# A change to a kernel

A Trainium2 kernel in raw Bass. Each change is traced through the code before it is run; then its result is given, and at the end why.

## The inputs

From the reference program:

~~~python
kernel_name = 'mk_prb_d1_jaxref_r8_b80a78'
~~~

The reference program's inputs, by name, type and shape:

~~~text
L0_attn_x: float32 [2, 2048, 128]
L0_attn_W_spin: float32 [128, 128]
L0_attn_b_spin: float32 [128]
L0_attn_W_global: float32 [128, 128]
L0_attn_W_J: float32 [128, 128]
L0_attn_beta: float32 [1]
L0_ffn_Wg: float32 [16, 128]
L0_ffn_bg: float32 [16]
L0_ffn_Wgu: float32 [16, 128, 256]
L0_ffn_bgu: float32 [16, 256]
L0_ffn_Wd: float32 [16, 128, 128]
L0_ffn_bd: float32 [16, 128]
~~~

## The kernel

This version passes the check below. Parts that the changes do not touch are left out, as marked.

~~~python
from contextlib import ExitStack
import concourse.bass as bass
from concourse import mybir
F32 = mybir.dt.float32
F32R = mybir.dt.float32r
BF16 = mybir.dt.bfloat16
U32 = mybir.dt.uint32
I32 = mybir.dt.int32
ALU = mybir.AluOpType
ACT = mybir.ActivationFunctionType
AX = mybir.AxisListType
P = 128
# ... lines 13 to 15 left out
def build(nc, x, W_spin, b_spin, W_global, W_J, beta, Wg, bg, Wgu, bgu, Wd, bd, out):
    NB, N, D = x.shape
    NE, _, F2 = Wgu.shape
    F = F2 // 2
    assert D == P and F == P and N == 2048 and NB == 2 and NE == 16
    TB = N // P
    NT = NB * TB
    CB = TB // 4
    NCH = NT // 4
    NSB = NCH
    STEPS = NSB * TB
    NSLOT_TILES = 2 * NT + NE
    NG = NSLOT_TILES // 4
    WC = F2 + D
    AC = D + NE
    SCALE = 1.0 / float(D) ** 0.5
# ... lines 32 to 34 left out
    MOE_AT = 5 * TB
    x_v = x.rearrange("b (p t) d -> b p t d", p=P)
    out_v = out.rearrange("b (p t) d -> b p t d", p=P)
    slots_x = nc.dram_tensor("slots_x", [NSLOT_TILES * P, D], F32, kind="Internal").ap()
    slots_y = nc.dram_tensor("slots_y", [NSLOT_TILES * P, D], F32, kind="Internal").ap()
    slots_x_v = slots_x.rearrange("(s p) d -> p s d", p=P)
    slots_y_v = slots_y.rearrange("(s p) d -> p s d", p=P)
    with ExitStack() as ctx:
        def sb(name, shape, dt=F32):
            return ctx.enter_context(nc.sbuf_tensor(name, shape, dt))
        def over(*groups):
            for group in groups[:-1]:
                with ExitStack() as turn:
                    yield [turn.enter_context(nc.sbuf_tensor(*t)) for t in group]
            yield [sb(*t) for t in groups[-1]]
# ... lines 50 to 56 stand in the diff
        (late,), (rows1,) = over((("late", [P, 2 * TB * D], F32),), (("rows1", [P, 2, TB, D], F32R),))
        rows = [sb("rows0", [P, 2, TB, D], F32R), rows1]
        gq = sb("gq", [P, 3, 2, 512], F32R)
        sl = sb("sl", [P, NT, AC])
        field, logit = sl[:, :, 0:D], sl[:, :, D:AC]
        (w3_st,), (ph,) = over((("w3_st", [P, 4, P], F32),), (("ph", [P, RING, 512], F32R),))
        (wg_f,), (pl,) = over((("wg_f", [NE, P], F32),), (("pl", [P, RING, 512], F32R),))
# ... lines 64 to 70 stand in the diff
        ident = sb("ident", [P, P])
        onesr = sb("onesr", [P, P], F32R)
        tri = sb("tri", [P, P], BF16)
        onesb = sb("onesb", [P, P], BF16)
# ... lines 75 to 78 left out
        AEh, AEl = sb("AEh", [P, NB, D + 2], F32R), sb("AEl", [P, NB, D], F32R)
# ... lines 80 to 83 left out
        stats = sb("stats", [P, NT, 6])
        mv = sb("mv", [P, NT, 2])
        rstd = sb("rstd", [P, NT])
        shift = sb("shift", [P, NT])
        epsc = sb("epsc", [P, 1])
        xsum = sb("xsum", [P, NB, CB + 1])
        mx4 = sb("mx4", [P, 4, 4])
        rden = sb("rden", [P, 4])
        w_slot = sb("w_slot", [P, NG, 4])
        warm = sb("warm", [P, 1])
        iot = sb("iot", [P, NSLOT_TILES], I32)
        mk = sb("mk", [P, 8, NT])
        w12 = sb("w12", [P, 2, NT])
        posu = sb("posu", [P, 2, NT], U32)
# ... lines 98 to 104 stand in the diff
        bufs = [late[:, 512 * k:512 * k + 512] for k in range(8)]
        KEY, OH1, OH2, TOT, INC, RANK = (w.rearrange("p (t e) -> p t e", t=NT) for w in bufs[0:6])
        MASK = bufs[6].rearrange("p (e t) -> p e t", e=NE)
        count_of = bufs[5][0:1, 0:NSLOT_TILES]
        small = bufs[7][:, 0:5 * NE].rearrange("p (k e) -> p k e", e=NE)
        rev, j128 = bufs[7][:, 5 * NE:6 * NE], bufs[7][:, 6 * NE:6 * NE + NT]
        def slot_hl(k):
            return tuple(w[:, k].rearrange("p (a b) -> p a b", a=4) for w in (ph, pl))
        slotT = [slot_hl(0), slot_hl(1)]
# ... lines 114 to 117 left out
        MX = PS[:, 4:6]
        O = PS[:, 6:8]
        T = MX
        ld_x = [sem(f"ld_x{c}") for c in range(NCH)]
        ld_w, ld_g, ld_o = sem("ld_w"), sem("ld_g"), sem("ld_o")
        ld_b, ld_e, ld_e0 = sem("ld_b"), sem("ld_e"), sem("ld_e0")
        consts, route_consts, zeroed = sem("consts"), sem("route_consts"), sem("zeroed")
        dchain = sem("dchain")
        dev_in, dev_out, rstd_ready = sem("dev_in"), sem("dev_out"), sem("rstd_ready")
        xn_ready = [sem("xn_ready0"), sem("xn_ready1")]
        folded, turned_w, w_out = sem("folded"), sem("turned_w"), sem("w_out")
        w_cut, bend_fill, bend_out = sem("w_cut"), sem("bend_fill"), sem("bend_out")
        h_fill, h_out, h_cut = sem("h_fill"), sem("h_out"), sem("h_cut")
        row_h, row_l = [sem("row_h0"), sem("row_h1")], [sem("row_l0"), sem("row_l1")]
        s_fill, s_hi, s_lo = sem("s_fill"), sem("s_hi"), sem("s_lo")
        exp_done, pv_done = sem("exp_done"), sem("pv_done")
        mx_fill, mx_free = sem("mx_fill"), sem("mx_free")
        nmz_ready, cr_done = sem("nmz_ready"), sem("cr_done")
        e_fill, e_free = sem("e_fill"), sem("e_free")
        mean_ready, grow_ready = sem("mean_ready"), sem("grow_ready")
        o_hi, o_lo = sem("o_hi"), sem("o_lo")
        tanh_ready = sem("tanh_ready")
        wfold, w_row, w_hi, w_lo = sem("wfold"), sem("w_row"), sem("w_hi"), sem("w_lo")
        b_one, bd_hi, bd_lo, wbd_clear, wbd_in = sem("b_one"), sem("bd_hi"), sem("bd_lo"), sem("wbd_clear"), sem("wbd_in")
        dlt, exp_dlt = sem("dlt"), sem("exp_dlt")
        oh_ready, routed, eid_ready, route_done = sem("oh_ready"), sem("routed"), sem("eid_ready"), sem("route_done")
        scat = [sem("scat0"), sem("scat1")]
        weights_in, w_kept, ones_in = sem("weights_in"), sem("w_kept"), sem("ones_in")
        route_dve, route_pool = sem("route_dve"), sem("route_pool")
        xg_in = [sem("xg_in0"), sem("xg_in1")]
        y_out = [sem("y_out0"), sem("y_out1")]
        t_fill, t_hi, t_lo = sem("t_fill"), sem("t_hi"), sem("t_lo")
# ... lines 150 to 157 stand in the diff
        GLOBAL_AT = {11: 0, 13: 1}
        COUNT_AT = {17: 0, 19: 1}
        def field_at(i):
            k, r = divmod(i - 24, TB)
            return (k, r // 2) if k >= 0 and r in (0, 2) and k not in (4, 7) else None
        def query_at(i):
            return i // TB + 2 if i % TB == 12 and i // TB + 2 < NSB else None
        s_order = [("T", 0), ("T", 1), ("T", 2), ("G", 0), ("T", 3), ("G", 1)]
        e_order = [("S", 0, h) for h in range(8)]
        for i in range(STEPS):
            if i == MOE_AT:
                e_order += [("F", 4, 0), ("F", 4, 1)]
            s_order.append(("X", i))
            if i in TURN_AT:
                s_order.append(("T", TURN_AT[i]))
# ... lines 173 to 178 left out
            if i in COUNT_AT:
                e_order.append(("R", COUNT_AT[i]))
            if field_at(i):
                e_order.append(("F", *field_at(i)))
# ... lines 183 to 190 stand in the diff
            return range(-(-4 * j // 3), -(-4 * (j + 1) // 3)) if j < 12 else ()
        def rows_fill(g):
            return g if isinstance(g, int) and g < 2 else 2 * g - 2
        def gated_fill(g):
            return g + NG if isinstance(g, int) and g >= NG - 2 else 2 * g + 3
        def bc(ap, shape, at):
            return ap.unsqueeze(at).broadcast_to(shape)
        def tiles4(ap):
            return ap.rearrange("p (a b) -> p a b", a=4)
        block = ctx.enter_context(nc.Block())
        @block.sync
        def _(sp):
            with nc.allow_non_contiguous_dma(reason="small vectors"):
                def load_x(c):
                    b, t = c // CB, 4 * (c % CB)
                    sp.dma_start(xn[:, 4 * c:4 * c + 4], x_v[b][:, t:t + 4]).then_inc(ld_x[c], 16)
                load_x(0)
                sp.dma_start(w3_st[:, 0], W_spin).then_inc(ld_w, 16)
                sp.dma_start(spinT[:, 0:1], b_spin.unsqueeze(1)).then_inc(ld_w, 16)
                sp.dma_start(w3_st[:, 1], W_J).then_inc(ld_w, 16)
                load_x(1)
                sp.dma_start(w3_st[0:NE, 3], Wg).then_inc(ld_g, 16)
                sp.dma_start(wg_f[:, 0:1], bg.unsqueeze(1)).then_inc(ld_g, 16)
                sp.dma_start(w3_st[:, 2], W_global).then_inc(ld_g, 16)
                load_x(2)
                load_x(3)
                sp.dma_start(betac[:], beta.partition_broadcast(P)).then_inc(ld_o, 16)
                for c in range(CB, NCH):
                    load_x(c)
                sp.dma_start(b_st[:, 0:F2], bgu).then_inc(ld_b, 16)
                sp.dma_start(b_st[:, F2:WC], bd).then_inc(ld_b, 16)
                sp.dma_start(w_f[:, :, 0:F2], Wgu.rearrange("e k n -> k e n")).then_inc(ld_e, 16)
                sp.dma_start(wgu0, Wgu[:, 0].partition_broadcast(P)).then_inc(ld_e0, 16)
                sp.dma_start(w_f[:, :, F2:WC], Wd.rearrange("e k n -> k e n")).then_inc(ld_e, 16)
# ... lines 225 to 231 stand in the diff
                sp.wait_ge(bd_hi, 1)
                sp.wait_ge(bd_lo, 1)
# ... lines 234 to 249 stand in the diff
                def results_out(g, u):
                    sp.wait_ge(y_ready, g - 1)
                    sp.dma_start(slots_y_v[:, bass.ds(4 * g - 8, 4)], xy[:, 2 + u]).then_inc(y_out[u], 16)
                rows_in(0, 0)
                rows_in(1, 1)
                with sp.Fori(1, NG // 2 - 1) as j:
                    for u in range(2):
                        rows_in(2 * j + u, u)
# ... lines 258 to 270 stand in the diff
        def _(pool):
            g = nc.gpsimd
            g.memset(ident[:], 0.0).then_inc(consts, 1)
            g.memset(epsc[:], EPS).then_inc(consts, 1)
            g.memset(bend[:, 0:1], 0.0).then_inc(consts, 1)
            pool.wait_ge(consts, 3)
            g.affine_select(out=ident[:], in_=ident[:], compare_op=ALU.not_equal, fill=1.0, base=0,
                            pattern=[[-1, P]], channel_multiplier=1).then_inc(consts, 1)
            g.memset(tri[:], 1.0).then_inc(consts, 1)
            pool.wait_ge(consts, 5)
            g.affine_select(out=tri[:], in_=tri[:], compare_op=ALU.is_gt, fill=0.0, base=0,
                            pattern=[[1, P]], channel_multiplier=-1).then_inc(consts, 1)
# ... lines 283 to 289 stand in the diff
            g.memset(AEh[0:1, :, D:D + 1].bitcast(F32), 1.0).then_inc(consts, 1)
            g.memset(wbd[:].bitcast(F32), 0.0).then_inc(wbd_clear, 1)
            def rows_hi(c):
                g.tensor_copy(rows[c // CB][:, 0, 4 * (c % CB):4 * (c % CB) + 4], xn[:, 4 * c:4 * c + 4]).then_inc(row_h[c // CB], 1)
            def rows_lo(c):
                b, t = c // CB, 4 * (c % CB)
                g.tensor_tensor(rows[b][:, 1, t:t + 4], xn[:, 4 * c:4 * c + 4], rows[b][:, 0, t:t + 4].bitcast(F32),
                                ALU.subtract).then_inc(row_l[b], 1)
            for c in range(CB):
                pool.wait_ge(xn_ready[0], c + 1)
                rows_hi(c)
# ... lines 301 to 304 left out
            for k in range(4):
                q = slice(k * NE // 4, (k + 1) * NE // 4)
                g.tensor_tensor(w_f[:, q, 0:F2], w_f[:, q, 0:F2], wgu0[:, q], ALU.subtract).then_inc(wfold, 1)
            pool.wait_ge(wfold, 4)
            g.memset(MASK, 1.0).then_inc(route_consts, 1)
            g.tensor_scalar(rev, iot[:, 0:NE], -1.0, float(NE), ALU.mult, ALU.add).then_inc(route_consts, 1)
            g.tensor_scalar(j128, iot[:, 0:NT], float(P), None, ALU.mult).then_inc(route_consts, 1)
# ... lines 312 to 314 left out
            for k in range(4):
                q = slice(k * NE // 4, (k + 1) * NE // 4)
                g.tensor_copy(wh[:, q], w_f[:, q]).then_inc(w_hi, 1)
                pool.wait_ge(w_hi, k + 1)
                g.tensor_tensor(wl[:, q], w_f[:, q], wh[:, q].bitcast(F32), ALU.subtract).then_inc(w_lo, 1)
            full, flat = [P, NT, NE], [P, NE, NT]
            for c in range(2):
                pool.wait_ge(route_dve, c + 1)
                g.tensor_tensor(KEY, KEY, bc(rev, full, 1), ALU.mult).then_inc(route_pool, 1)
            pool.wait_ge(route_dve, 3)
            g.tensor_tensor(ohb.rearrange("p (t e) -> p t e", t=NT), OH1, OH2, ALU.add).then_inc(oh_ready, 1)
            INC_E, TOT_E = (w.rearrange("p (e t) -> p e t", e=NE) for w in (bufs[4], bufs[3]))
            pool.wait_ge(route_dve, 4)
            g.tensor_tensor(INC_E, INC_E, TOT_E, ALU.subtract).then_inc(route_pool, 1)
            pool.wait_ge(route_dve, 5)
            pool.wait_ge(route_pool, 3)
            g.tensor_tensor(INC_E, INC_E, bc(small[:, 4], flat, 2), ALU.add).then_inc(route_pool, 1)
# ... lines 332 to 334 left out
            pool.wait_ge(zeroed, 16)
            pool.wait_ge(s_hi, s_no["T", NCH - 1] + 1)
            for c in range(2):
                if c:
                    pool.wait_ge(route_done, 1)
                    for k in range(CB, NCH):
                        t = 4 * (k - CB)
                        pool.wait_ge(row_h[1], k - CB + 1)
                        g.tensor_tensor(rows[1][:, 1, t:t + 4, 1:D], xn[:, TB + t:TB + t + 4, 1:D],
                                        rows[1][:, 0, t:t + 4, 1:D].bitcast(F32), ALU.subtract)
                    g.memset(rows[1][:, 0, :, 0:1].bitcast(F32), 1.0)
                    g.memset(rows[1][:, 1, :, 0:1].bitcast(F32), 0.0).then_inc(row_l[1], 1)
                    pool.wait_ge(scat[0], 16 * NT)
# ... lines 348 to 350 left out
                for t in range(NT):
                    pool.indirect_dma_start(slots_x, bass.IndirectOffsetOnAxis(ap=posu[:, c, t:t + 1], axis=0),
                                            xn[:, t], None).then_inc(scat[c], 16)
            def weights_out(n):
                u = n % 2
                pool.wait_ge(xg_in[u], 16 * (n // 2 + 1))
                g.tensor_copy(w_slot[:, n], xy[:, u, :, 0]).then_inc(w_kept, 1)
                pool.wait_ge(w_kept, n + 1)
                g.memset(xy[:, u, :, 0], 1.0).then_inc(ones_in, 1)
            weights_out(0)
# ... lines 361 to 387 stand in the diff
            def three(o, ah, al, bh, bl, start=True, stop=True):
                mm(o, ah, bh, start=start, stop=False)
                mm(o, ah, bl, start=False, stop=False)
# ... lines 391 to 396 left out
            def e_bank(*use):
                n = e_no[use]
# ... lines 399 to 401 left out
            def mx_bank(k, q):
                n = mx_no(k, q)
                if n >= 2:
                    before, use = divmod(n - 2, 17)
                    if use == 16:
                        pe.wait_ge(cr_done, before + 1)
# ... lines 408 to 410 left out
            pe.wait_ge(consts, 4)
# ... lines 412 to 416 left out
            turn(O[:, 0, 2 * P:3 * P], w3_st[:, 2], ident[:]).then_inc(turned_w, 1)
            mm(O[:, 1, 0:P], w3_st[:, 1], spinT[:], start=True, stop=True).then_inc(bend_fill, 1)
            def turn_tokens(c):
                o = s_bank("T", c)
                pe.wait_ge(xn_ready[c // CB], c % CB + 1)
# ... lines 422 to 424 left out
            def queries(k):
                o = s_bank("G", k)
                b, c = k // CB, k % CB
                pe.wait_ge(s_lo, s_no["T", k] + 1)
# ... lines 429 to 452 left out
            def spins_and_logits(b, h):
                o = e_bank("S", b, h)
                pe.wait_ge(s_lo, s_no["T", CB * b + h // 2] + 1)
# ... lines 456 to 459 left out
                m.then_inc(e_fill, 1)
            pe.wait_ge(w_cut, 1)
            for c in range(CB):
                pe.wait_ge(s_hi, s_no["T", c] + 1)
                if c == 2:
                    queries(1)
                for a in range(4):
                    maxima(0, 4 * c + a, a, c)
                    if a % 2:
# ... lines 469 to 474 stand in the diff
                o = s_bank("X", i)
                if j == 0:
                    pe.wait_ge(cr_done, k + 1)
                    if b and k == CB:
                        pe.wait_ge(s_lo, s_no["T", NCH - 1] + 1)
                three(o, xT[b][:, 0, j * P:(j + 1) * P], xT[b][:, 1, j * P:(j + 1) * P],
                      gq[:, k % 3, 0], gq[:, k % 3, 1]).then_inc(s_fill, 1)
            def values(i):
                k, j = divmod(i, TB)
                b = k // CB
                if j == 0 and k >= 2:
                    pe.wait_ge(o_lo, k - 1)
                if j == 0 and k in (5, 6):
                    pe.wait_ge(y_ready, NG)
                if k == 0 and j % 4 == 0:
                    pe.wait_ge(row_l[0], j // 4 + 1)
                if k == CB and j == 0:
                    pe.wait_ge(row_l[1], 1)
                pe.wait_ge(s_lo, s_no["X", i] + 1)
                m = three(O[:, k % 2], rows[b][:, 0, j], rows[b][:, 1, j], ph[:, i % RING], pl[:, i % RING],
                          start=j == 0, stop=j == TB - 1)
                m.then_inc(pv_done, 1)
            def global_row(b):
                o = e_bank("M", b)
                pe.wait_ge(mean_ready, b + 1)
                mm(o[:, 0:P], mean_bc[:], Cg[:], start=True, stop=True).then_inc(e_fill, 1)
            def count_pairs(k):
                o = e_bank("R", k)
                pe.wait_ge(oh_ready, 1)
                mm(o, (onesb, tri)[k][:], ohb, start=True, stop=True).then_inc(e_fill, 1)
            def fields(k, h):
                o = e_bank("F", k, h)
                b = k // CB
                pe.wait_ge(o_lo, k + 1)
                pe.wait_ge(grow_ready, b + 1)
                for a in range(2):
                    w, q = D + 2, slice((2 * h + a) * P, (2 * h + a + 1) * P)
                    mm(o[:, a * w:(a + 1) * w], oTh[:, q], AEh[:, b], start=True, stop=False)
                    mm(o[:, a * w:(a + 1) * w], oTl[:, q], AEh[:, b], start=False, stop=False)
                    m = mm(o[:, a * w:a * w + D], oTh[:, q], AEl[:, b], start=False, stop=True)
                m.then_inc(e_fill, 1)
            def step(i):
                k, j = divmod(i, TB)
# ... lines 518 to 522 left out
                if k + 1 < NSB:
                    for q in maxima_at(j):
                        maxima(k + 1, q, q // 4, q % 4)
                    if j == 13:
# ... lines 527 to 532 stand in the diff
                    global_row(GLOBAL_AT[i])
                if i in COUNT_AT:
                    count_pairs(COUNT_AT[i])
                if field_at(i):
                    fields(*field_at(i))
            for i in range(MOE_AT):
                step(i)
            wh2, wl2, wbd2 = (w[:].rearrange("p e n -> p (e n)") for w in (wh, wl, wbd))
            def experts_of(g, table, top):
                _, columns = nc.values_load_multi_w_load_instructions(
# ... lines 543 to 553 stand in the diff
                    cols = bass.ds(e, F2)
                    m = three(PS[:, 2 * u + a // 2, (a % 2) * F2:(a % 2 + 1) * F2], xh[:, a], xl[:, a], wh2[:, cols], wl2[:, cols])
                m.then_inc(gu_done, 1)
            def turn_gated(g, u, bank):
                pe.wait_ge(ga_ready, g + 1)
                for a in range(4):
                    m = turn(T[:, bank, a * P:(a + 1) * P], gu_sb[:, u, 1, a * P:(a + 1) * P], ident[:])
                m.then_inc(t_fill, 1)
            def down(u, at_w, at_b):
                gh, gl = gatedT[u]
                for a in range(4):
                    cols = bass.ds(at_w[a] + F2, D)
                    o = O[:, u, a * P:(a + 1) * P]
                    mm(o, onesr[:], wbd2[:, bass.ds(at_b[a], D)], start=True, stop=False)
                    m = three(o, gh[:, a], gl[:, a], wh2[:, cols], wl2[:, cols], start=False)
                m.then_inc(y_done, 1)
            TOP_W, TOP_B = (NE - 1) * WC, (NE - 1) * D
            def expert_step(g, u, rows=True, results=True):
                columns = experts_of(g, 0, TOP_W)
                if results:
                    down_w, down_b = experts_of(g - 2, 0, TOP_W), experts_of(g - 2, 1, TOP_B)
                pe.wait_ge(t_lo, rows_fill(g) + 1)
                if rows:
                    turn_slots(1 - u, 0, g + 2)
                gate_up(u, columns)
                turn_gated(g - 1, 1 - u, 1 if rows else 0)
# ... lines 580 to 596 stand in the diff
            expert_step(2, 0)
            expert_step(3, 1)
            with pe.Fori(2, NG // 2 - 1) as j:
                expert_step(2 * j, 0)
                expert_step(2 * j + 1, 1)
            expert_step(NG - 2, 0)
            expert_step(NG - 1, 1, rows=False)
            at_w, at_b = experts_of(NG - 2, 0, TOP_W), experts_of(NG - 2, 1, TOP_B)
            pe.wait_ge(t_lo, gated_fill(NG - 2) + 1)
            down(0, at_w, at_b)
            turn_gated(NG - 1, 1, 1)
            at_w, at_b = experts_of(NG - 1, 0, TOP_W), experts_of(NG - 1, 1, TOP_B)
            pe.wait_ge(t_lo, gated_fill(NG - 1) + 1)
            down(1, at_w, at_b)
            pe.wait_ge(up_ready, NG)
            for i in range(MOE_AT, STEPS):
# ... lines 613 to 615 left out
            fields(7, 0)
            fields(7, 1)
        @block.scalar
        def _(act):
            A = nc.scalar.activation
            def deviation(c):
                act.wait_ge(dev_in, c + 1)
                A(rstd[:, 4 * c:4 * c + 4], mv[:, 4 * c:4 * c + 4, 1], ACT.Sqrt, bias=epsc[:]).then_inc(dev_out, 1)
            def normalise(c):
# ... lines 625 to 627 left out
                ins.then_inc(xn_ready[c // CB], 1)
            def tokens_hi(c):
                n, b = s_no["T", c], c // CB
                act.wait_ge(s_fill, n + 1)
                A(xT[b][:, 0, 512 * (c % CB):512 * (c % CB) + 512], S[:, n % 3], ACT.Identity,
                  accum_out=xsum[:, b, c % CB:c % CB + 1]).then_inc(s_hi, 1)
            def queries_hi(k):
                n = s_no["G", k]
                act.wait_ge(s_fill, n + 1)
                A(gq[:, k % 3, 0], S[:, n % 3], ACT.Copy).then_inc(s_hi, 1)
            def spins_out(b, h):
                act.wait_ge(e_fill, e_no["S", b, h] + 1)
                t = b * TB + 2 * h
                A(sl[:, t:t + 2], E[:, 0:2 * AC].rearrange("p (a n) -> p a n", a=2), ACT.Copy).then_inc(e_free, 1)
            act.wait_ge(consts, 3)
# ... lines 643 to 647 left out
            A(wglT[:], O[:, 0, 2 * P:3 * P], ACT.Copy).then_inc(w_out, 1)
            act.wait_ge(bend_fill, 1)
            A(bend[:, 1:P], O[:, 1, 1:P], ACT.Copy, scale=SCALE).then_inc(bend_out, 1)
# ... lines 651 to 657 left out
            A(Cg[:], O[:, 1, 2 * P:3 * P], ACT.Copy).then_inc(h_out, 1)
# ... lines 659 to 663 left out
            A(RGh[:], O[:, 0, 0:AC], ACT.Copy).then_inc(w_out, 1)
# ... lines 665 to 684 left out
            A(warm[:], epsc[:], ACT.Exp)
            def exponent(i):
                n = s_no["X", i]
                act.wait_ge(s_fill, n + 1)
                A(S[:, n % 3], S[:, n % 3], ACT.Exp).then_inc(exp_done, 1)
            def prob_hi(i):
                n = s_no["X", i]
                if i >= RING:
                    act.wait_ge(pv_done, i - RING + 1)
                act.wait_ge(exp_done, i + 1)
                A(ph[:, i % RING], S[:, n % 3], ACT.Copy).then_inc(s_hi, 1)
            def shift_in(k):
                n = mx_no(k, 16)
                act.wait_ge(mx_fill, n + 1)
                A(gq[0:1, k % 3, 0], MX[0:1, n % 2], ACT.Copy).then_inc(cr_done, 1)
            def values_hi(k):
                if k == 0:
# ... lines 702 to 707 stand in the diff
                    act.wait_ge(ld_o, 16)
                A(field[:, 4 * k:4 * k + 4], field[:, 4 * k:4 * k + 4], ACT.Tanh, scale=betac[:]).then_inc(tanh_ready, 1)
            def step(i):
                k, j = divmod(i, TB)
# ... lines 712 to 717 left out
                if j == 13 and k + 1 < NSB:
                    shift_in(k + 1)
                if i in SPIN_AT:
                    spins_out(*SPIN_AT[i])
                if j == 2 and k and k != 5:
# ... lines 723 to 728 stand in the diff
                if 34 <= i < 38:
                    if i == 34:
                        act.wait_ge(route_done, 1)
                    c = i - 34
                    A(rows[1][:, 0, 4 * c:4 * c + 4, 1:D], xn[:, TB + 4 * c:TB + 4 * c + 4, 1:D], ACT.Copy).then_inc(row_h[1], 1)
            shift_in(0)
# ... lines 735 to 745 stand in the diff
                act.wait_ge(t_fill, n + 1)
                A(gatedT[u][0], tiles4(T[:, bank]), ACT.Copy).then_inc(t_hi, 1)
            def sigmoid_half(g, u):
                act.wait_ge(gate_ready, g + 1)
                if not (isinstance(g, int) and g == 0):
                    act.wait_ge(ga_ready, g)
                A(th[:], gu_sb[:, u, 0], ACT.Tanh, scale=ALPHA).then_inc(th_ready, 1)
            def y_copy(g, u):
                act.wait_ge(y_done, g + 1)
                if g >= 2:
                    act.wait_ge(y_out[u], 16 * (g // 2))
# ... lines 757 to 765 stand in the diff
                u, more = n % 2, int(n + 1 < NG)
                if more:
                    rows_hi(2 * n, 0, n + 1, 1 - u)
# ... lines 769 to 772 left out
            y_copy(NG - 2, 0)
            gated_hi(2 * NG - 1, 1, NG - 1, 1)
            y_copy(NG - 1, 1)
            for i in range(MOE_AT, STEPS):
# ... lines 777 to 780 left out
        def _(dve):
            v = nc.vector
            count = [0]
            def link(ins):
                count[0] += 1
                ins.then_inc(dchain, 1)
                dve.wait_ge(dchain, count[0])
            def moments(c):
                dve.wait_ge(ld_x[c], 16)
# ... lines 790 to 802 left out
            def lo(use, dst, high):
                n = s_no[use]
                dve.wait_ge(s_hi, n + 1)
                v.tensor_tensor(dst, S[:, n % 3], high.bitcast(F32), ALU.subtract).then_inc(s_lo, 1)
# ... lines 807 to 820 left out
            def mean_step(b):
                dve.wait_ge(s_hi, s_no["T", CB * b + CB - 1] + 1)
                link(v.tensor_reduce(xsum[:, b, CB:CB + 1], xsum[:, b, 0:CB], AX.X, ALU.add))
                link(v.tensor_scalar(xsum[:, b, CB:CB + 1], xsum[:, b, CB:CB + 1], 1.0 / N, None, ALU.mult))
                v.tensor_scalar(mean_bc[:], ident[:], 0.0, xsum[:, b, CB:CB + 1], ALU.mult, ALU.add).then_inc(mean_ready, 1)
            def global_in(b):
                dve.wait_ge(e_fill, e_no["M", b] + 1)
                dve.wait_ge(w_cut, 1)
                v.tensor_tensor(grow[:, b], E[0:1, 0:P], brow[:], ALU.add).then_inc(e_free, 1)
                dve.wait_ge(e_free, e_no["M", b] + 1)
                link(v.tensor_copy(AEh[0:1, b, 0:D], grow[:, b]))
                v.tensor_tensor(AEl[0:1, b], grow[:, b], AEh[0:1, b, 0:D].bitcast(F32), ALU.subtract).then_inc(grow_ready, 1)
            def values_lo(k):
                dve.wait_ge(o_hi, k + 1)
                v.tensor_tensor(oTl[:], O[:, k % 2], oTh[:].bitcast(F32), ALU.subtract).then_inc(o_lo, 1)
            def combine(k, h):
                w = D + 2
                dve.wait_ge(e_fill, e_no["F", k, h] + 1)
                parts = E[:, 0:2 * w].rearrange("p (a n) -> p a n", a=2)
                link(v.reciprocal(rden[:, 2 * h:2 * h + 2], parts[:, :, D]))
                for a in range(2):
                    t = 4 * k + 2 * h + a
                    ins = v.scalar_tensor_tensor(out=field[:, t], in0=parts[:, a, 0:D], scalar=rden[:, 2 * h + a:2 * h + a + 1],
# ... lines 844 to 847 left out
            v.tensor_scalar(spinT[:, 1:P], w3_st[:, 0, 1:P], w3_st[:, 0, 0:1], None, ALU.subtract).then_inc(folded, 1)
            inverse(0)
            dve.wait_ge(ld_g, 48)
            v.tensor_scalar(wg_f[:, 1:P], w3_st[0:NE, 3, 1:P], w3_st[0:NE, 3, 0:1], None, ALU.subtract).then_inc(folded, 1)
# ... lines 852 to 859 left out
            v.tensor_tensor(Hl[:], O[:, 1, P:2 * P], Hh[:].bitcast(F32), ALU.subtract).then_inc(h_cut, 1)
# ... lines 861 to 865 left out
            for b in range(NB):
                ins = v.tensor_tensor(AEl[:, b], O[:, 0, 0:D], AEh[:, b, 0:D].bitcast(F32), ALU.subtract)
# ... lines 868 to 886 left out
            dve.wait_ge(consts, 13)
# ... lines 888 to 890 left out
            v.tensor_scalar(up_bias, up_bias, 1.0, None, ALU.add).then_inc(b_one, 1)
# ... lines 892 to 896 left out
            def route(piece):
                if piece == 0:
                    dve.wait_ge(e_free, e_no["S", 1, 7] + 1)
                    dve.wait_ge(route_consts, 4)
                    link(v.tensor_reduce(mk[:, 0], logit, AX.X, ALU.max))
                    v.tensor_tensor(KEY, logit, bc(mk[:, 0], full, 2), ALU.is_equal).then_inc(route_dve, 1)
# ... lines 903 to 907 left out
                elif piece == 2:
                    link(v.tensor_reduce(mk[:, 2], logit, AX.X, ALU.max))
                    v.tensor_tensor(KEY, logit, bc(mk[:, 2], full, 2), ALU.is_equal).then_inc(route_dve, 1)
                    v.tensor_tensor(mk[:, 4], mk[:, 2], mk[:, 0], ALU.subtract).then_inc(dlt, 1)
                elif piece == 3:
                    dve.wait_ge(route_pool, 2)
                    link(v.tensor_reduce(mk[:, 3], KEY, AX.X, ALU.max))
                    v.tensor_tensor(OH2, KEY, bc(mk[:, 3], full, 2), ALU.is_equal).then_inc(route_dve, 1)
# ... lines 916 to 920 left out
                elif piece == 5:
                    dve.wait_ge(e_fill, e_no["R", 0] + 1)
                    v.tensor_copy(TOT_E, E.rearrange("p (t e) -> p e t", t=NT)).then_inc(e_free, 1)
                    dve.wait_ge(e_free, e_no["R", 0] + 1)
                    link(v.tensor_tensor_scan(INC_F, bufs[6], TOT_F, 0.0, ALU.mult, ALU.add))
                    v.tensor_copy(small[:, 0], INC_E[:, :, NT - 1]).then_inc(route_dve, 1)
# ... lines 927 to 930 left out
                elif piece == 7:
                    link(v.memset(small[:, 2], 1.0))
                    link(v.tensor_tensor_scan(ends[:], small[:, 2], small[:, 1], 0.0, ALU.mult, ALU.add))
                    link(v.tensor_tensor(small[:, 3], ends[:], small[:, 1], ALU.subtract))
                    v.tensor_scalar(small[:, 4], small[:, 3], float(P), None, ALU.mult).then_inc(route_dve, 1)
                elif piece == 8:
                    dve.wait_ge(e_fill, e_no["R", 1] + 1)
                    dve.wait_ge(route_pool, 4)
                    v.tensor_tensor(RANK, E.rearrange("p (t e) -> p t e", t=NT), INC_E.rearrange("p e t -> p t e"),
                                    ALU.add).then_inc(e_free, 1)
                    dve.wait_ge(e_free, e_no["R", 1] + 1)
                    v.tensor_copy(small[:, 0], small[:, 1]).then_inc(route_dve, 1)
                elif piece in (9, 10):
                    c = piece - 9
                    dve.wait_ge(route_pool, 5 + c)
                    link(v.tensor_reduce(mk[:, 6], (KEY, TOT)[c], AX.X, ALU.add))
                    v.tensor_copy(posu[:, c], mk[:, 6]).then_inc(routed, 1)
                    dve.wait_ge(routed, c + 1)
                elif piece == 11:
                    link(v.tensor_tensor(at_or_after, bc(iot[0:1, :], size, 2), bc(ends[0:1, 0:NE - 1], size, 1), ALU.is_ge))
                elif piece == 12:
                    link(v.tensor_reduce(count_of, at_or_after, AX.X, ALU.add))
                    v.tensor_scalar(eid[:, 0], count_of, float(WC), None, ALU.mult)
                    v.tensor_scalar(eid[:, 1], count_of, float(D), None, ALU.mult).then_inc(eid_ready, 1)
                    dve.wait_ge(eid_ready, 1)
                    v.tensor_copy(small[:, 0], small[:, 1]).then_inc(route_done, 1)
# ... lines 957 to 971 stand in the diff
                        queries_lo(query_at(i - 1))
                if k + 1 < NSB:
                    for q in maxima_at(j):
# ... lines 975 to 985 left out
                if i == 12:
                    mean_step(1)
                if i == 13:
# ... lines 989 to 994 stand in the diff
            dve.wait_ge(bd_hi, 1)
            v.tensor_tensor(bd_hl[1], b_st[:, F2:WC], bd_hl[0].bitcast(F32), ALU.subtract).then_inc(bd_lo, 1)
# ... lines 997 to 1002 stand in the diff
                t3 = PS[:, 2 * u:2 * u + 2].rearrange("p b (a f s) -> p (b a) f s", a=2, s=2)
                gate, up = (gu_sb[:, u, s].rearrange("p (a f) -> p a f", a=4) for s in range(2))
                v.tensor_scalar(gate, t3[:, :, :, 0], LIMIT, 0.5, ALU.min, ALU.mult).then_inc(gate_ready, 1)
                v.tensor_scalar(up, t3[:, :, :, 1], 1.0 - LIMIT, 1.0 + LIMIT, ALU.max, ALU.min).then_inc(up_ready, 1)
            def gated(g, u):
                dve.wait_ge(th_ready, g + 1)
# ... lines 1009 to 1027 stand in the diff
                expert_step(2 * j, 0)
                expert_step(2 * j + 1, 1)
            expert_step(NG - 2, 0)
            expert_step(NG - 1, 1, rows=False)
            gated(NG - 1, 1)
            slot_lo(2 * NG - 1, 1, gatedT[1])
            for i in range(MOE_AT, STEPS):
                step(i)
            prob_lo(STEPS - 1)
# ... lines 1037 to 1044 stand in the diff
    import numpy as _np
    import concourse.bacc as _bacc
    from concourse import mybir as _mybir
    from concourse.bass_utils import run_bass_kernel_spmd as _run
# ... lines 1049 to 1059 left out
~~~

## The check

Each version is built for the chip and then run in the instruction-level simulator with its race detector on. The run must end, and the outputs must be finite and agree with the reference within bounds. A version can fail by a data race, a semaphore race, a deadlock, NaN or inf, wrong values, a read of memory that it has not written, or a refusal by the build. The simulator fills memory that was never written with NaN and refuses most reads of bytes that still belong to an earlier tile.

## Change 1, to the kernel above

~~~diff
--- before.py
+++ after.py
@@ -50,7 +50,7 @@
         def sem(name):
             return ctx.enter_context(nc.semaphore(name))
         xn = sb("xn", [P, NT, D])
-        (late_out,), (gu_sb, xy), (xT0,) = over((("late_out", [P, NSB - 2, 4, D], F32),),
+        (made, gy), (gu_sb, xy), (xT0,) = over((("made", [P, 6, 4, D], F32), ("gy", [P, 2, 4, D], F32)),
                                                 (("gu_sb", [P, 2, 2, 512], F32), ("xy", [P, 4, 4, D], F32)),
                                                 (("xT0", [P, 2, N], F32R),))
         xT = [xT0, sb("xT1", [P, 2, N], F32R)]
@@ -64,7 +64,7 @@
         wh = sb("wh", [P, NE, WC], F32R)
         (w_f,), (wl,) = over((("w_f", [P, NE, WC], F32),), (("wl", [P, NE, WC], F32R),))
         wbd = sb("wbd", [P, NE, D], F32R)
-        early_out = sb("early_out", [P, 2, 4, D])
+        xs = sb("xs", [P, 2, 4, D])
         oTh, oTl = sb("oTh", [P, 512], F32R), sb("oTl", [P, 512], F32R)
         nmz = sb("nmz", [P, 4, P])
         th = sb("th", [P, 512])
@@ -98,7 +98,7 @@
         ends = sb("ends", [P, NE])
         eid = sb("eid", [1, 2, NSLOT_TILES], I32)
         b_st = th[0:NE, 0:WC]
-        ohb = early_out[:, 1].rearrange("p a d -> p (a d)").bitcast(BF16)[:, 0:NT * NE]
+        ohb = xs[:, 1].rearrange("p a d -> p (a d)").bitcast(BF16)[:, 0:NT * NE]
         bd_hl = [oTh[0:NE, 0:D], oTl[0:NE, 0:D]]
         mean_bc = wglT
         wgu0 = late[:].rearrange("p (e n) -> p e n", e=NE)
@@ -150,8 +150,8 @@
         gu_done, y_done = sem("gu_done"), sem("y_done")
         gate_ready, up_ready, ga_ready = sem("gate_ready"), sem("up_ready"), sem("ga_ready")
         th_ready, au_ready, y_ready = sem("th_ready"), sem("au_ready"), sem("y_ready")
-        gat = [[sem(f"gat{c}{p}") for p in range(2)] for c in range(2)]
-        fin_ready = sem("fin_ready")
+        gat = [sem("gat0"), sem("gat1")]
+        x_added, both_added, fin_ready = sem("x_added"), sem("both_added"), sem("fin_ready")
         stored = [sem("stored0"), sem("stored1")]
         TURN_AT = {i: 4 + i for i in range(4)}
         SPIN_AT = {2 + h: (1, h) for h in range(8)}
@@ -183,8 +183,6 @@
         e_order += [("F", 7, 0), ("F", 7, 1)]
         s_no = {u: n for n, u in enumerate(s_order)}
         e_no = {u: n for n, u in enumerate(e_order)}
-        def out_tokens(k):
-            return early_out[:, k] if k < 2 else late_out[:, k - 2]
         def mx_no(k, q):
             return k * 17 + q
         def maxima_at(j):
@@ -225,7 +223,7 @@
                 sp.wait_ge(consts, 10)
                 sp.dma_start(
                     slots_x.rearrange("(p r) d -> p (r d)", p=P).rearrange("p (a n) -> p a n", n=4 * D),
-                    bc(early_out[:, 0].rearrange("p a d -> p (a d)"), [P, NSLOT_TILES // 4, 4 * D], 1)).then_inc(zeroed, 16)
+                    bc(xs[:, 0].rearrange("p a d -> p (a d)"), [P, NSLOT_TILES // 4, 4 * D], 1)).then_inc(zeroed, 16)
                 sp.wait_ge(b_one, 1)
                 sp.wait_ge(wfold, 4)
                 sp.dma_start(w_f[0:1, :, 0:F2], b_st[:, 0:F2]).then_inc(w_row, 16)
@@ -234,16 +232,20 @@
                 sp.wait_ge(wbd_clear, 1)
                 sp.dma_start(wbd[0:1].bitcast(F32), bd_hl[0].bitcast(F32)).then_inc(wbd_in, 16)
                 sp.dma_start(wbd[1:2].bitcast(F32), bd_hl[1].bitcast(F32)).then_inc(wbd_in, 16)
+                def tokens_in(k):
+                    if k >= 2:
+                        sp.wait_ge(x_added, k - 1)
+                    sp.dma_start(xs[:, k % 2], x_v[k // CB][:, 4 * (k % CB):4 * (k % CB) + 4]).then_inc(ld_x[k], 16)
+                sp.wait_ge(zeroed, 16)
+                tokens_in(0)
+                sp.wait_ge(e_fill, e_no["R", 1] + 1)
+                for k in range(1, 5):
+                    tokens_in(k)
                 for c in range(2):
                     sp.wait_ge(scat[c], 16 * NT)
                 sp.wait_ge(s_fill, s_no["X", CB * TB - 1] + 1)
                 for u in range(2):
                     sp.dma_start(xy[:, u], slots_x_v[:, 4 * u:4 * u + 4]).then_inc(xg_in[u], 16)
-                def tokens_in(k):
-                    sp.dma_start(out_tokens(k), x_v[k // CB][:, 4 * (k % CB):4 * (k % CB) + 4]).then_inc(ld_x[k], 16)
-                sp.wait_ge(zeroed, 16)
-                tokens_in(0)
-                tokens_in(1)
                 def rows_in(g, u):
                     sp.wait_ge(t_fill, rows_fill(g) + 1)
                     sp.dma_start(xy[:, u], slots_x_v[:, bass.ds(4 * g + 8, 4)]).then_inc(xg_in[u], 16)
@@ -258,13 +260,13 @@
                         results_out(2 * j + u, u)
                 for g in range(NG - 2, NG + 2):
                     results_out(g, g % 2)
-                for u in range(2):
-                    sp.wait_ge(y_out[u], 16 * (NG // 2))
-                for k in range(2, NSB):
-                    tokens_in(k)
+                tokens_in(5)
+                tokens_in(6)
                 for k in range(NSB):
+                    if k == 4:
+                        tokens_in(7)
                     sp.wait_ge(fin_ready, k + 1)
-                    sp.dma_start(out_v[k // CB][:, 4 * (k % CB):4 * (k % CB) + 4], out_tokens(k)).then_inc(stored[k % 2], 16)
+                    sp.dma_start(out_v[k // CB][:, 4 * (k % CB):4 * (k % CB) + 4], made[:, k % 6]).then_inc(stored[k % 2], 16)
                 sp.wait_ge(stored[0], 16 * (NSB // 2))
                 sp.wait_ge(stored[1], 16 * (NSB // 2))
         @block.gpsimd
@@ -283,7 +285,7 @@
             g.memset(onesb[:], 1.0).then_inc(consts, 1)
             g.memset(onesr[:].bitcast(F32), 1.0).then_inc(consts, 1)
             g.iota(iot[:], [[1, NSLOT_TILES]], base=0, channel_multiplier=0).then_inc(consts, 1)
-            g.memset(early_out[:, 0], 0.0).then_inc(consts, 1)
+            g.memset(xs[:, 0], 0.0).then_inc(consts, 1)
             g.memset(nmz[:], 0.0).then_inc(consts, 1)
             g.memset(AEh[:, :, D:D + 2].bitcast(F32), 0.0).then_inc(consts, 1)
             pool.wait_ge(consts, 12)
@@ -361,27 +363,23 @@
             weights_out(1)
             for n in range(NG):
                 u = n % 2
+                if n + 2 < NG:
+                    weights_out(n + 2)
                 pool.wait_ge(up_ready, n + 1)
                 pool.wait_ge(gate_ready, n + 1)
                 g.tensor_tensor(gu_sb[:, u, 1], gu_sb[:, u, 1], gu_sb[:, u, 0], ALU.mult).then_inc(au_ready, 1)
-                if n + 2 < NG:
-                    weights_out(n + 2)
             pool.wait_ge(y_out[0], 16 * (NG // 2))
             pool.wait_ge(y_out[1], 16 * (NG // 2))
-            def gather(c, k):
-                if c == 0:
-                    pool.wait_ge(ld_x[k], 32)
-                else:
-                    pool.wait_ge(gat[0][k % 2], 64 * (k // 2 + 1))
-                for t in range(4):
-                    pool.indirect_dma_start(out_tokens(k)[:, t], None, slots_y,
-                                            bass.IndirectOffsetOnAxis(ap=posu[:, c, 4 * k + t:4 * k + t + 1], axis=0),
-                                            compute_op=ALU.add).then_inc(gat[c][k % 2], 16)
-            gather(0, 0)
             for k in range(NSB):
-                if k + 1 < NSB:
-                    gather(0, k + 1)
-                gather(1, k)
+                for c in range(2):
+                    if c and k >= 2:
+                        pool.wait_ge(both_added, k - 1)
+                    if c == 0 and k >= 6:
+                        pool.wait_ge(stored[k % 2], 16 * (k // 2 - 2))
+                    for t in range(4):
+                        pool.indirect_dma_start((made[:, k % 6], gy[:, k % 2])[c][:, t], None, slots_y,
+                                                bass.IndirectOffsetOnAxis(ap=posu[:, c, 4 * k + t:4 * k + t + 1], axis=0)
+                                                ).then_inc(gat[k % 2], 16)
         @block.tensor
         def _(pe):
             mm, turn = nc.tensor.matmul, nc.tensor.transpose
@@ -469,6 +467,11 @@
                         spins_and_logits(0, 2 * c + a // 2)
             pe.wait_ge(consts, 13)
             shift_row(0)
+            def turn_slots(u, bank, count):
+                pe.wait_ge(ones_in, count)
+                for a in range(4):
+                    m = turn(T[:, bank, a * P:(a + 1) * P], xy[:, u, a], ident[:])
+                m.then_inc(t_fill, 1)
             def score(i):
                 k, j = divmod(i, TB)
                 b = k // CB
@@ -527,6 +530,10 @@
                         shift_row(k + 1)
                 if i >= LAG and not MOE_AT <= i < MOE_AT + LAG:
                     values(i - LAG)
+                if i in (MOE_AT - 2, MOE_AT - 1):
+                    if i == MOE_AT - 2:
+                        pe.wait_ge(cr_done, MOE_AT // TB + 1)
+                    turn_slots(i % 2, i % 2, i % 2 + 1)
                 if i in SPIN_AT:
                     spins_and_logits(*SPIN_AT[i])
                 if i in GLOBAL_AT:
@@ -543,11 +550,6 @@
                     eid[0:1, table, bass.ds(4 * g, 4)], engines=(mybir.EngineType.PE,), min_val=0, max_val=top,
                     skip_runtime_bounds_check_because="the chip's own list of experts")
                 return columns
-            def turn_slots(u, bank, count):
-                pe.wait_ge(ones_in, count)
-                for a in range(4):
-                    m = turn(T[:, bank, a * P:(a + 1) * P], xy[:, u, a], ident[:])
-                m.then_inc(t_fill, 1)
             def gate_up(u, columns):
                 xh, xl = slotT[u]
                 for a, e in enumerate(columns):
@@ -580,17 +582,15 @@
                 if results:
                     down(u, down_w, down_b)
             values(MOE_AT - 2)
-            pe.wait_ge(cr_done, MOE_AT // TB + 1)
-            turn_slots(0, 0, 1)
-            turn_slots(1, 1, 2)
             values(MOE_AT - 1)
-            fields(4, 0)
+            pe.wait_ge(eid_ready, 1)
+            columns = experts_of(0, 0, TOP_W)
             pe.wait_ge(w_lo, 4)
             pe.wait_ge(wbd_in, 32)
-            pe.wait_ge(eid_ready, 1)
             pe.wait_ge(t_lo, rows_fill(0) + 1)
             pe.wait_ge(s_lo, s_no["X", MOE_AT - 1] + 1)
-            gate_up(0, experts_of(0, 0, TOP_W))
+            gate_up(0, columns)
+            fields(4, 0)
             fields(4, 1)
             pe.wait_ge(e_free, e_no["F", 4, 1] + 1)
             expert_step(1, 1, results=False)
@@ -702,6 +702,11 @@
                     act.wait_ge(wbd_in, 32)
                 act.wait_ge(pv_done, TB * (k + 1))
                 A(oTh[:], O[:, k % 2], ACT.Copy).then_inc(o_hi, 1)
+            def rows_hi(n, bank, g, u):
+                if not (isinstance(g, int) and g < 2):
+                    act.wait_ge(gu_done, g - 1)
+                act.wait_ge(t_fill, n + 1)
+                A(slotT[u][0], tiles4(T[:, bank]), ACT.Copy).then_inc(t_hi, 1)
             def squash(k):
                 act.wait_ge(e_free, e_no["F", k, 1] + 1)
                 if k == 0:
@@ -723,6 +728,9 @@
                     values_hi(k - 1)
                 if j == 12 and k and k != 5:
                     squash(k - 1)
+                if i in (MOE_AT - 2, MOE_AT - 1):
+                    act.wait_ge(pv_done, i - 1)
+                    rows_hi(i % 2, i % 2, i % 2, i % 2)
                 if i == 14:
                     act.wait_ge(dlt, 1)
                     A(mk[:, 5], mk[:, 4], ACT.Exp).then_inc(exp_dlt, 1)
@@ -735,11 +743,6 @@
             for i in range(MOE_AT):
                 step(i)
             values_hi(4)
-            def rows_hi(n, bank, g, u):
-                if not (isinstance(g, int) and g < 2):
-                    act.wait_ge(gu_done, g - 1)
-                act.wait_ge(t_fill, n + 1)
-                A(slotT[u][0], tiles4(T[:, bank]), ACT.Copy).then_inc(t_hi, 1)
             def gated_hi(n, bank, g, u):
                 if not (isinstance(g, int) and g < 2):
                     act.wait_ge(y_done, g - 1)
@@ -757,9 +760,6 @@
                 for a in range(4):
                     ins = A(xy[:, 2 + u, a], O[:, u, a * P:(a + 1) * P], ACT.Copy, scale=w_slot[:, g, a:a + 1])
                 ins.then_inc(y_ready, 1)
-            act.wait_ge(pv_done, MOE_AT)
-            rows_hi(0, 0, 0, 0)
-            rows_hi(1, 1, 1, 1)
             sigmoid_half(0, 0)
             squash(4)
             for n in range(1, NG):
@@ -957,15 +957,30 @@
             size = [1, NSLOT_TILES, NE - 1]
             at_or_after = late[0:1, 0:NSLOT_TILES * (NE - 1)].rearrange("p (t e) -> p t e", e=NE - 1)
             ROUTE_AT = {10: 0, 12: 1, 13: 2, 15: 3, 17: 4, 18: 5, 19: 6, 20: 7, 22: 8, 24: 9, 25: 10, 27: 11, 29: 12}
+            def slot_lo(n, bank, pair):
+                dve.wait_ge(t_hi, n + 1)
+                v.tensor_tensor(pair[1], tiles4(T[:, bank]), pair[0].bitcast(F32), ALU.subtract).then_inc(t_lo, 1)
+            def add_x(k):
+                dve.wait_ge(ld_x[k], 32)
+                dve.wait_ge(tanh_ready, k + 1)
+                f = field[:, 4 * k:4 * k + 4]
+                v.tensor_tensor(f, f, xs[:, k % 2], ALU.add).then_inc(x_added, 1)
+            def add_both(k):
+                dve.wait_ge(gat[k % 2], 128 * (k // 2 + 1))
+                v.tensor_tensor(made[:, k % 6], made[:, k % 6], gy[:, k % 2], ALU.add).then_inc(both_added, 1)
             def finish(k):
-                dve.wait_ge(gat[1][k % 2], 64 * (k // 2 + 1))
-                dve.wait_ge(tanh_ready, k + 1)
-                v.tensor_tensor(out_tokens(k), out_tokens(k), field[:, 4 * k:4 * k + 4], ALU.add).then_inc(fin_ready, 1)
-            FINISH_AT = {MOE_AT + 13 + 6 * k: k for k in range(6)}
+                dve.wait_ge(both_added, k + 1)
+                dve.wait_ge(x_added, k + 1)
+                v.tensor_tensor(made[:, k % 6], made[:, k % 6], field[:, 4 * k:4 * k + 4], ALU.add).then_inc(fin_ready, 1)
+            ADD_X_AT = {40: 0, 54: 1, 66: 2, 78: 3, 83: 4, 110: 5, 126: 6}
+            BOTH_AT = {MOE_AT + 10 + 6 * k: k for k in range(7)}
+            FINISH_AT = {MOE_AT + 11 + 6 * k: k for k in range(7)}
             def step(i):
                 k, j = divmod(i, TB)
                 if i and i != MOE_AT:
                     prob_lo(i - 1)
+                    if i == MOE_AT - 1:
+                        slot_lo(0, 0, slotT[0])
                     if i - 1 in TURN_AT:
                         tokens_lo(TURN_AT[i - 1])
                     if query_at(i - 1):
@@ -989,6 +1004,10 @@
                     global_in(1)
                 if i in ROUTE_AT:
                     route(ROUTE_AT[i])
+                if i in ADD_X_AT:
+                    add_x(ADD_X_AT[i])
+                if i in BOTH_AT:
+                    add_both(BOTH_AT[i])
                 if i in FINISH_AT:
                     finish(FINISH_AT[i])
             v.tensor_copy(bd_hl[0], b_st[:, F2:WC]).then_inc(bd_hi, 1)
@@ -997,6 +1016,7 @@
             for i in range(MOE_AT):
                 step(i)
             prob_lo(MOE_AT - 1)
+            slot_lo(1, 1, slotT[1])
             values_lo(4)
             def gate_up(g, u):
                 dve.wait_ge(gu_done, g + 1)
@@ -1009,19 +1029,14 @@
                 dve.wait_ge(au_ready, g + 1)
                 v.scalar_tensor_tensor(out=gu_sb[:, u, 1], in0=th[:], scalar=1.0, in1=gu_sb[:, u, 1],
                                        op0=ALU.add, op1=ALU.mult).then_inc(ga_ready, 1)
-            def slot_lo(n, bank, pair):
-                dve.wait_ge(t_hi, n + 1)
-                v.tensor_tensor(pair[1], tiles4(T[:, bank]), pair[0].bitcast(F32), ALU.subtract).then_inc(t_lo, 1)
             def expert_step(g, u, rows=True):
                 gated(g - 1, 1 - u)
                 if rows:
                     slot_lo(2 * g, 0, slotT[1 - u])
                 gate_up(g, u)
                 slot_lo(2 * g + (1 if rows else 0), 1 if rows else 0, gatedT[1 - u])
-            slot_lo(0, 0, slotT[0])
-            slot_lo(1, 1, slotT[1])
+            gate_up(0, 0)
             combine(4, 0)
-            gate_up(0, 0)
             combine(4, 1)
             expert_step(1, 1)
             with dve.Fori(1, NG // 2 - 1) as j:
@@ -1037,8 +1052,12 @@
             values_lo(7)
             combine(7, 0)
             combine(7, 1)
-            finish(6)
-            finish(7)
+            add_both(7)
+            dve.wait_ge(both_added, NSB)
+            dve.wait_ge(ld_x[7], 32)
+            link(v.tensor_tensor(made[:, 1], made[:, 1], xs[:, 1], ALU.add))
+            dve.wait_ge(tanh_ready, NSB)
+            v.tensor_tensor(made[:, 1], made[:, 1], field[:, NT - 4:NT], ALU.add).then_inc(fin_ready, 1)
 _INS = ["L0_attn_x", "L0_attn_W_spin", "L0_attn_b_spin", "L0_attn_W_global", "L0_attn_W_J", "L0_attn_beta",
         "L0_ffn_Wg", "L0_ffn_bg", "L0_ffn_Wgu", "L0_ffn_bgu", "L0_ffn_Wd", "L0_ffn_bd"]
 def kernel(**inputs):
~~~

### Trace

1. The diff, hunk by hunk.
 - `late_out` becomes `made` [P,6,4,D] plus `gy` [P,2,4,D], sharing bytes with `gu_sb`/`xy` and `xT0`.
 - `early_out` becomes `xs`, and `ohb` sits in `xs[:,1]`.
 - `gat` shrinks to two semaphores; `x_added` and `both_added` are new.
 - Sync: token loads move ahead of the first `xy` loads. Loads 5 and 6 follow the MoE, and load 7 goes inside the store loop.
 - Pool: `weights_out(n + 2)` moves before the multiply. Gathers lose `compute_op` and target `made[:, k % 6]` and `gy[:, k % 2]`.
 - PE, ACT, DVE: the first two slot transposes and their hi copies move into steps 78 and 79, and the first lo copy into DVE's step 79. `gate_up(0)` precedes `fields(4,0)`.
 - DVE: `add_x`, `add_both`, a new `finish`, and a new tail.

2. Space. `made` is 6·4·128·4 = 12288 B and `gy` is 4096 B, 16384 together. `gu_sb`+`xy` is 8192+8192 and `xT0` is 2·2048·4 = 16384. The three groups are equal and `xs` keeps `early_out`'s size. There is no growth.

3. Is `xs[:,0]` free at `tokens_in(0)`? Its last reader is the zeroing DMA, and `sp.wait_ge(zeroed, 16)` stands before the load. `xs[:,1]` holds `ohb`, read by `count_pairs(0)` and `(1)` at steps 17 and 19. `sp.wait_ge(e_fill, e_no["R", 1] + 1)` closes that.

4. Later token loads. Loads 2, 3, 4 wait for `x_added` 1, 2, 3, given at DVE steps 40, 54, 66. Can sync starve someone meanwhile? The `wbd`, `w_row` and `zeroed` DMAs are earlier in its queue; only the `xy` loads wait, until about step 66, and PE wants them at 78. `add_x(k)` needs `squash(k)`: ACT steps 28, 44, 60, 76 against DVE 40, 54, 66, 78. `squash(4)` runs before step 80, `squash(5)` at 108 (add at 110) and `squash(6)` at 124 (add at 126). No cycle.

5. `add_x` writes `field` in place. `tanh_ready` orders it after ACT. `logit` occupies other columns. The later same-engine read in `finish` is fenced by `dve.wait_ge(x_added, k + 1)`, which the Trainium skill asks for, since a Vector read after write is not safe by order alone.

6. PE at step 78: `cr_done` must reach 80//16+1 = 6, and ACT's `shift_in(5)` runs at step 77. `maxima_at` is empty for j ≥ 12, so T banks 0 and 1 (the MX banks) have no user left. `turn_slots(0,0,1)` then `(1,1,2)` wait `ones_in` 1 and 2, which Pool gives after `xg_in`. O's open accumulation is in another bank, so its written bits survive.

7. Do the slot writes hit live probabilities? `slotT` takes ring slots 0 and 1. RING and LAG are defined in left-out lines. After the loop stand `values(MOE_AT - 2)` and `values(MOE_AT - 1)`, hence LAG is 2. ACT waits `pv_done` 77 at step 78 (values 0..76 done) and 78 at step 79. With RING 4, slot 0 last held 76 and slot 1 held 77, while 78 and 79 sit in 2 and 3: exact. RING 4 is also the smallest that fits two slot pairs and two gated pairs, but the defining line is unseen. DVE writes the lows only after `t_hi`, hence after the same waits.

8. Cycle among engines at 78/79? ACT 78 needs PE `values(76)`, which needs `s_lo` of X76 from DVE step 77. ACT 79 needs `values(77)`, which needs DVE step 78. DVE step 79 needs `t_hi` 1 from ACT 78. All point backwards. `gated_hi` later uses the other slots; `values_hi(4)` waits `pv_done` 80, replacing the removed wait.

9. The new head of the MoE. PE `gate_up(0)` writes banks 0 and 1 after `s_lo` of X79, `t_lo` 1 and `w_lo` 4. `fields(4,·)` follows. DVE runs `slot_lo(1)`, `values_lo(4)`, `gate_up(0)`, `combine(4,0)`, `combine(4,1)`, which matches. ACT's `sigmoid_half(0)` needs `gate_ready` 1 and then `squash(4)` needs the combines. `gate_up(1)` on banks 2 and 3 still follows `e_free` of F(4,1). `eid_ready` is waited before the register loads. It closes.

10. Pool's move. At n, `weights_out(n+2)` needs `rows_in(n)`. For n = 0 and 1 that needs `t_fill` 1 and 2 only. For n = 10, `rows_in(10)` needs `t_fill` 19, the transposes at the head of PE's `expert_step(9)`, and sync must have passed `results_out(9)`, i.e. `y_ready` 8: group 7, put out by `down` in `expert_step(9)`. That needs multiplies up to 8, already issued. For n = 17, the last with n+2 < 20, the distance is the same. No deadlock.

11. First gathers. Pool waits both `y_out` for 160, so every `xy[2:4]` store has landed, and `gu_sb`'s readers precede those results. `made` and `gy` are then free, and `slots_y` is complete.

12. Reuse. `gy[:, k % 2]` for k ≥ 2 waits `both_added` k−1, which is `add_both(k-2)`. `made[:,0]` at k = 6 waits `stored[0]` ≥ 16, and `made[:,1]` at k = 7 waits `stored[1]` ≥ 16. Stores 0 and 2 share `stored[0]`, and nothing prevents both being in flight. The Trainium skill warns that a wait on a shared semaphore can be filled partly by the later DMA's engines, so this is a real doubt. Store 0 is issued after step 91 and store 2 after step 103, and Pool reaches the wait after `both_added` 4 at step 108, so store 0 has long landed in time, though not by a proven edge.

13. `gat` has the same trait: `add_both(0)` wants 128 on `gat[0]`, while Pool may already have issued k = 2's first four gathers on it. The old `finish(0)` waited 64 on `gat[1][0]`, and old `gather(1,2)` waited only on `gat[0][0]`, so that overlap existed in a passing version on the Pool queue. This is evidence about the detector there, not proof for the sync queue's stores.

14. Counts and the tail. Each k posts 8·16 = 128; k = 7 wants 512 on `gat[1]`, from k = 1, 3, 5, 7. BOTH runs at 90..126 and FINISH at 91..127. Gather 6 needs store 0, which needs `fin_ready` 1; sync before it needs `x_added` 4 and 5 (steps 78 and 83). `tokens_in(7)` needs `x_added` 6 at step 110, before `finish(4)` at 115. The tail uses `made[:,1]` = 7 % 6, waits `both_added` 8 and `ld_x[7]` 32, adds `xs[:,1]` through `link`, then the field after `tanh_ready` 8. Each output is the two expert rows plus x plus tanh, so only the rounding order changes.

15. Weighing. Lifetimes, counts and queue orders close on the printed lines. The riskiest new access is the gather into `made[:,0]` at k = 6, held by `pool.wait_ge(stored[k % 2], 16 * (k // 2 - 2))`. A strict detector could call that a semaphore race with store 2, or a data race. Next is the ring-slot reuse at step 78, closed by `act.wait_ge(pv_done, i - 1)` if RING is 4. The forecast is a pass, with the shared `stored` semaphore as the main doubt.

Verdict before the run: it passes the check (chance of passing: 70 in 100).

### Result

The version failed with a semaphore race.

~~~text
SemaphoreRace: DVE (I-5702) waits for semaphore $189 gat0 >= 128, which can be met by Pool (I-622) (incremented it to 16), Pool (I-625) (incremented it to 32), Pool (I-628) (incremented it to 48), Pool (I-631) (incremented it to 64), Pool (I-634) (incremented it to 80), Pool (I-637) (incremented it to 96), Pool (I-640) (incremented it to 112), Pool (I-643) (incremented it to 128) and also by Pool (I-634) (incremented it to 80), Pool (I-637) (incremented it to 96), Pool (I-640) (incremented it to 112), Pool (I-643) (incremented it to 128), Pool (I-670) (incremented it to 144), Pool (I-673) (incremented it to 160), Pool (I-676) (incremented it to 176), Pool (I-679) (incremented it to 192): on hardware the wait may pass after either.
~~~

## Trying a fix

Step 13 named it: `add_both(0)` (I-5702) waits for `gat0` at 128, while k = 2's `c == 0` gathers (I-670 to I-679) can already count. Pool must take `both_added` before those gathers. Step 12's shared `stored` is the same slip; same-parity stores must be chained.

~~~diff
--- before.py
+++ after.py
@@ -266,4 +266,6 @@
                     if k == 4:
                         tokens_in(7)
+                    if k >= 2:
+                        sp.wait_ge(stored[k % 2], 16 * (k // 2))
                     sp.wait_ge(fin_ready, k + 1)
                     sp.dma_start(out_v[k // CB][:, 4 * (k % CB):4 * (k % CB) + 4], made[:, k % 6]).then_inc(stored[k % 2], 16)
@@ -373,5 +375,5 @@
             for k in range(NSB):
                 for c in range(2):
-                    if c and k >= 2:
+                    if c == 0 and k >= 2:
                         pool.wait_ge(both_added, k - 1)
                     if c == 0 and k >= 6:
~~~

Gathers of k are now issued after `add_both(k - 2)`, so after its wait on the same `gat`; `gy` stays covered by queue order. Store 2 increments `stored[0]` only after store 0 landed, so Pool's wait for 16 is exact, and likewise for store 3. No bytes or semaphores are added, and every new wait looks back. The remaining risk is a fault hidden in left-out lines, such as the ring slots at steps 78 and 79. Chance of passing: 84 in 100.

The patched version passed the check.

The pass confirms that the two hunks together satisfy the check; neither was run alone, and the patched version was not run on a chip. The patch cures the fault but adds more order than needed: the gathers into `made` no longer overlap `add_both(k - 2)`, and store k now waits for store k - 2. A separate semaphore per slice would keep both overlaps. Calling the shared `stored` the same slip is read from the code, since no run reported it.

## Why change 1 failed

The message's rule, that the wait may pass after either set, agrees with the Trainium skill's DMA page: two DMAs in flight sharing a semaphore can fill each other's count. The message counts whole gathers; on a chip the excess comes from SDMA engines that run ahead while another lags, so a chip can be harmed. Before the change, Pool's own waits on `gat[0][k % 2]` put later increments after the counted ones.

The trace in hindsight. Step 13 found the overlap on `gat[0]`, then excused it by saying that the same overlap stood in the passing kernel. There it was harmless, because the later increments came after the counted ones.

In that kernel `gather(1, 2)`, the next to increment `gat[1][0]`, first waited `gat[0][k % 2]` for 128, the full count of `gather(0, 2)`. That gather is issued after `gather(1, 0)`. Because each engine's increment is a strongly ordered write, all 16 engines posting for `gather(0, 2)` means `gather(1, 0)` has landed. That is likely what the checker honoured too. For `gat[0][0]`, `gather(1, 0)` had waited for 64 before `gather(0, 2)` was issued. The change removed both waits.

Step 12 dismissed a second fault by timing ("long landed in time"). Before k = 6, Pool has only waited for `both_added` 4, so stores 0 and 2 may both be in flight on `stored[0]` while the wait asks for 16. No run reported it. In the patched version `sp.wait_ge(stored[k % 2], 16 * (k // 2))` keeps store 2 from being issued until store 0 has landed.

Step 15's claim that lifetimes and counts close was false: the wait on `gat[0]` does not prove that its gathers landed, and the reuse of `made[:,0]` rests on the ambiguous `stored[0]` wait. It also ranked the shared `stored` semaphore as the main doubt, while the reported race was on `gat[0]`.

To carry over. When gathers or stores of alternate slices share a completion semaphore and a wait asks for the earlier slice's count, check that each DMA of the later slice that increments this semaphore is ordered after that wait, or after the increments that it counts. A second wait that shows that the earlier DMAs have landed is enough, if the engine that issues the later DMAs takes it before it issues them. A wait that guards only part of the later slice, here only `c` = 1, does not do this.
